# A change to a kernel

A Trainium2 kernel in raw Bass. Each change is traced through the code before it is run; then its result is given, and at the end why.

## The inputs

From the reference program:

~~~python
kernel_name = 'mk_seq_preln_d1_jaxref_r4_a006e2'
~~~

The reference program's inputs, by name, type and shape:

~~~text
L0_attn_x: float32 [2, 2048, 256]
L0_attn_wq: float32 [256, 256]
L0_attn_bq: float32 [256]
L0_attn_wk: float32 [256, 256]
L0_attn_bk: float32 [256]
L0_attn_wv: float32 [256, 256]
L0_attn_bv: float32 [256]
L0_attn_wo: float32 [256, 256]
L0_attn_bo: float32 [256]
L0_attn_w3d: float32 [3, 256]
L0_attn_b3d: float32 [3]
L0_ffn_gate_w: float32 [8, 256]
L0_ffn_gate_bias: float32 [8]
L0_ffn_w1: float32 [8, 256, 256]
L0_ffn_w3: float32 [8, 256, 256]
L0_ffn_w2: float32 [8, 256, 256]
L0_ffn_sw1: float32 [512, 256]
L0_ffn_sw3: float32 [512, 256]
L0_ffn_sw2: float32 [256, 512]
~~~

## The kernel

This version passes the check below. Parts that the changes do not touch are left out, as marked.

~~~python
import concourse.bass as bass
from concourse import mybir
from contextlib import ExitStack
P = 128
NB, S, D = 2, 2048, 256
NT = NB * S // P
TB = S // P
GT = 4
GB = TB // GT
KC = D // P
NX, TOPK = 8, 2
XW = D + NX
# ... lines 13 to 24 left out
NE = 8
# ... lines 26 to 52 left out
def attention_and_experts(nc, x, wv, bv, woT, bo, w3dT, b3d, gateT, gate_bias, wT, sw13T, sw2T, out):
# ... lines 54 to 59 left out
    outer = ExitStack()
    X = outer.enter_context(nc.sbuf_tensor("X", [P, NT, XW], f32))
    st1 = outer.enter_context(nc.sbuf_tensor("st1", [P, NT, 6], f32))
    mv1 = outer.enter_context(nc.sbuf_tensor("mv1", [P, NT, 2], f32))
    ident = outer.enter_context(nc.sbuf_tensor("ident", [P, P], f32))
    eps_col = outer.enter_context(nc.sbuf_tensor("eps_col", [P, 1], f32))
    std1 = outer.enter_context(nc.sbuf_tensor("std1", [P, NT], f32))
    rstd1 = outer.enter_context(nc.sbuf_tensor("rstd1", [P, NT], f32))
    table = outer.enter_context(nc.sbuf_tensor("table", [P, 1], f32))
    before = outer.enter_context(nc.sbuf_tensor("before", [P, P], bf16))
    ones_b = outer.enter_context(nc.sbuf_tensor("ones_b", [P, P], bf16))
    one8 = outer.enter_context(nc.sbuf_tensor("one8", [P, NX], f32))
    keep = outer.enter_context(nc.sbuf_tensor("keep", [P, NX, NT], f32))
    rank = outer.enter_context(nc.sbuf_tensor("rank", [P, NX], f32))
    tile_id = outer.enter_context(nc.sbuf_tensor("tile_id", [P, NSLOT], f32))
    gbias = outer.enter_context(nc.sbuf_tensor("gbias", [P, NX], f32))
    with ExitStack() as first:
        XT_hi = first.enter_context(nc.sbuf_tensor("XT_hi", [P, 2, KC, GT * P], f32r))
        XT_lo = first.enter_context(nc.sbuf_tensor("XT_lo", [P, 2, KC, GT * P], f32r))
    with ExitStack() as first:
        QT = first.enter_context(nc.sbuf_tensor("QT", [P, S], f32r))
        KTh = first.enter_context(nc.sbuf_tensor("KTh", [P, S], f32r))
        KTl = first.enter_context(nc.sbuf_tensor("KTl", [P, S], f32r))
    def whole_and_low(name, shape):
        with nc.sbuf_tensor(name + "_raw", shape, f32) as raw:
            pass
        return raw, outer.enter_context(nc.sbuf_tensor(name + "_lo", shape, f32r))
    sw13_hi = outer.enter_context(nc.sbuf_tensor("sw13_hi", [P, KC, 2 * NS], f32r))
    sw13_raw, sw13_lo = whole_and_low("sw13", [P, KC, 2 * NS])
    sw2_hi = outer.enter_context(nc.sbuf_tensor("sw2_hi", [P, MC, D], f32r))
    sw2_raw, sw2_lo = whole_and_low("sw2", [P, MC, D])
    with ExitStack() as first:
        XN = first.enter_context(nc.sbuf_tensor("XN2", [P, 2, GT, D], f32))
        XT2_hi = first.enter_context(nc.sbuf_tensor("XT2_hi", [P, 2, KC, GT * P], f32r))
        XT2_lo = first.enter_context(nc.sbuf_tensor("XT2_lo", [P, 2, KC, GT * P], f32r))
    with ExitStack() as first:
        def of_choice(name, shape, dt=f32):
            return first.enter_context(nc.sbuf_tensor(name, shape, dt))
        of_choice("ahead_of_choice", [P, N_AT])
        logit = of_choice("logit", [P, NT, NX])
        score = of_choice("score", [P, NT, NX])
        pick = [of_choice(f"pick{k}", [P, NT, NX]) for k in range(TOPK)]
        tmp = of_choice("tmp", [P, NT, NX])
        biased = of_choice("biased", [P, NT, NX])
# ... lines 104 to 114 stand in the diff
        wst = sb("wst", [P, KC, 6])
        wmv = sb("wmv", [P, KC, 2])
        M_hi = sb("M_hi", [P, KC, MW], f32r)
        M_lo = sb("M_lo", [P, KC, MW], f32r)
        bv_col = sb("bv_col", [P, 2, KC])
        bo_all = sb("bo_all", [P, D])
        b3_all = sb("b3_all", [P, 3])
        shift = sb("shift", [P, XW])
        w3_sq = sb("w3_sq", [P, KC, 3])
        reach = sb("reach", [P, 3])
        most = sb("most", [P, 2])
        part = sb("part", [P, 2])
        blank = sb("blank", [P, RW])
        no_row = sb("no_row", [P, NSLOT])
        one_zero = sb("one_zero", [P, TB, 2])
        st = sb("st", [P, TB, 6])
        mv = sb("mv", [P, TB, 2])
        std = sb("std", [P, TB])
        rstd = sb("rstd", [P, TB])
        VO = sb("VO", [P, TB, VW], f32r)
        pos = sb("pos", [P, TB, 3])
        pmax = sb("pmax", [P, 1])
        pbits = sb("pbits", [P, 1], i32)
        magic = sb("magic", [P, 1])
        hsum = sb("hsum", [P, TB, 3])
        l = sb("l", [P, TB, 3])
        terms = sb("terms", [P, TB, 9])
        t3 = sb("t3", [P, TB, 3])
        t3b = sb("t3b", [P, TB, 3])
        nrm = sb("nrm", [P, TB, 2])
        nrm2 = sb("nrm2", [P, TB, 2, 2])
        rden = sb("rden", [P, GT])
        with ExitStack() as first:
            def early(name, shape):
                return first.enter_context(nc.sbuf_tensor(name, shape, f32))
            wv_raw = early("wv_raw", [P, KC, D])
            woT_raw = early("woT_raw", [P, KC, D])
            FQ = early("FQ", [P, TB, P // KR, KR])
            FK = early("FK", [P, TB, P // KR, KR])
            wo_raw = early("wo_raw", [P, KC, D])
            bv_all = early("bv_all", [P, 2, KC, P])
# ... lines 156 to 162 stand in the diff
        wo_ps, w3_ps, wog_ps = bank[2], bank[3][:, 0:PW], bank[3][:, 16:16 + KC * NX]
        P_ps = bank[4][:, 0:GT * PW].rearrange("p (t c) -> p t c", t=GT)
        F_ps = bank[4:8]
        O_ps = (bank[4:8], bank[0:4])
        Q_ps = bank[0:4]
        N_ps = bank[4:8]
        s_x = [sem(f"s_x_group{g}") for g in range(GB)]
        s_zero = sem("s_zero")
        s_wv = sem("s_wv")
        s_wo = sem("s_wo")
        s_w3 = sem("s_w3")
        s_bcol = sem("s_bcol")
        s_b3 = sem("s_b3")
        s_bo = sem("s_bo")
        s_wst = sem("s_wst")
        s_wmv = sem("s_wmv")
        s_wot = sem("s_wot")
        s_wor = sem("s_wor")
        s_wog = sem("s_wog")
        s_wogr = sem("s_wogr")
        s_xg = sem("s_xg")
        s_st1 = sem("s_st1")
        s_mv1 = sem("s_mv1")
        s_xn0 = sem("s_xn0")
        s_t0 = sem("s_t0")
        s_h0 = sem("s_h0")
        s_lgc = sem("s_lgc")
        s_w = [sem(f"s_w{k}") for k in range(2)]
        s_shi = sem("s_shi")
        s_gate = sem("s_gate")
        s_std0 = sem("s_std0")
        s_rstd0 = sem("s_rstd0")
        s_re = sem("s_re")
        s_ex0 = sem("s_ex0")
        s_const2 = sem("s_const2")
        s_wc = sem("s_wc")
        s_w3m = sem("s_w3m")
        s_w3c = sem("s_w3c")
        s_Mps = sem("s_Mps")
        s_const = sem("s_const")
        s_cps = sem("s_cps")
        s_bv = sem("s_bv")
        s_shift = sem("s_shift")
        s_xc = sem("s_xc")
        s_chi = sem("s_chi")
        s_M = sem("s_M")
        s_st = sem("s_st")
        s_mv = sem("s_mv")
        s_std = sem("s_std")
        s_rstd = sem("s_rstd")
        s_T = sem("s_T")
        s_xth = sem("s_xth")
        s_xtl = sem("s_xtl")
        s_vps = [sem(f"s_vps{i}") for i in range(2)]
# ... lines 217 to 226 left out
        s_part = sem("s_part")
        s_magic = sem("s_magic")
        s_fka = sem("s_fka")
        s_ft = sem("s_ft")
        s_fr = sem("s_fr")
        s_frd = sem("s_frd")
        s_q = sem("s_q")
        s_e2 = sem("s_e2")
        s_diag = sem("s_diag")
        s_dist = sem("s_dist")
        s_exp = sem("s_exp")
        s_eh = sem("s_eh")
        s_eh_act = sem("s_eh_act")
        s_el = sem("s_el")
        s_eb = sem("s_eb")
        s_acc = sem("s_acc")
        s_rd = sem("s_rd")
        s_x1 = sem("s_x1")
        def shared_piece(w):
            n = 2 * KC
            if w < n:
# ... lines 248 to 254 stand in the diff
            q0 = max(P * kt, GT * P * Q)
            w = GT * P * (Q + 1) - q0
            at = off(kt) + q0 - P * kt
            return E[:, at:at + w], q0, w
        blocks = [(Q, kt) for Q in range(GB) for kt in range(GT * Q + GT)]
        NBLK = len(blocks)
        halves = [range(0, GB // 2), range(GB // 2, GB)]
        sq_blocks = [(Q, kt) for half in halves for kt in range(GT * half[-1] + GT)
                     for Q in range(max(kt // GT, half[0]), half[-1] + 1)]
        N_HI_POOL = blocks.index((halves[1][0], 0))
        AHEAD = 3
        N_STAT = NBLK - 6 - TB
        N_EX0 = 21
        NROW = sum(GT * half[-1] + GT for half in halves)
        TURNS = [("Q", 0), ("K", 0), ("Q", 1), ("K", 1), ("Q", 2), ("Q", 3), ("K", 2), ("K", 3)]
        N_FIRST = 3
        BY_DVE = (0, 2)
        def copied_by_act(n):
            return sum(2 if TURNS[m][0] == "K" else 1 for m in range(n) if m not in BY_DVE)
        def copied_by_dve(n):
            return sum(m in BY_DVE for m in range(n))
# ... lines 276 to 280 left out
        @block.sync
        def _(sp):
            for b in range(NB):
                for g in range(GB):
                    n = b * GB + g
                    if b > 0:
                        sp.wait_ge(s_x[g], 16 * b)
                    sp.dma_start(X[:, n * GT:(n + 1) * GT, 0:D], x_v[:, n * GT:(n + 1) * GT, :]).then_inc(s_x[g], 16)
            sp.dma_start(gbias[:, :], gate_bias.rearrange("(a n) -> a n", a=1).to_broadcast([P, NX]))\
              .then_inc(s_gate, 16)
            sp.wait_ge(s_const, 11)
            for i in range(0, NSLOT, 9):
                w = min(9, NSLOT - i)
                sp.dma_start(xs_p[:, i:i + w, :], blank[:, :].unsqueeze(1).to_broadcast([P, w, RW]))\
                  .then_inc(s_zero, 16)
            sp.wait_ge(s_zero, 128)
            sp.dma_start(xs_p[:, :, HOME:HOME + 1], no_row[:, :].unsqueeze(2), allow_slow_non_contiguous=True)\
              .then_inc(s_zero, 16)
            sp.wait_ge(s_zero, 144)
            sp.wait_ge(s_q, NB * NBLK)
            sp.dma_start(sw13_raw[:, :, :], sw13T.rearrange("(c p) n -> p c n", p=P)).then_inc(s_w[0], 16)
            sp.dma_start(sw2_raw[:, :, :], sw2T.rearrange("(c p) n -> p c n", p=P)).then_inc(s_w[1], 16)
        @block.gpsimd
        def _(pool):
# ... lines 305 to 318 left out
            for b in range(NB):
                if b > 0:
                    pool.wait_ge(s_eb, b * NBLK + NE)
# ... lines 322 to 338 left out
                def diagonal(kt):
                    blk = E[:, off(kt):off(kt) + P]
                    pool.wait_ge(s_e2, b * NBLK + sq_blocks.index((kt // GT, kt)) + 1 + NQ)
# ... lines 342 to 346 left out
                def high_part(n):
                    blk, _, w = block_of(*blocks[n])
                    pool.wait_ge(s_exp, b * NBLK + n + 1)
                    pool.wait_ge(s_eb, b * NBLK + n + 1)
                    pool.tensor_copy(E_hi[:, n % NE, 0:w], blk).then_inc(s_eh, 1)
# ... lines 352 to 377 left out
                for n in range(NE):
# ... lines 379 to 381 left out
                for n in range(NE, N_HI_POOL):
# ... lines 383 to 396 left out
        @block.scalar
        def _(act):
# ... lines 399 to 409 left out
            for b in range(NB):
# ... lines 411 to 414 left out
                def group_hi(g):
                    for c in range(KC):
                        act.wait_ge(s_T, KC * (b * GB + g) + c + 1)
                        act.activation(XT_hi[:, g % 2, c, :], T_ps[g % 2][c][:, :], ACT.Copy).then_inc(s_xth, 1)
# ... lines 419 to 434 left out
                for g in range(GB):
# ... lines 436 to 440 left out
                    if b == 0 and g == 1:
                        act.wait_ge(s_cps, 1)
                        act.wait_ge(s_rps, 1)
                        act.activation(shift[:, :], bank[6][:, 0:XW], ACT.Copy).then_inc(s_c, 1)
# ... lines 445 to 482 left out
                def high_part(n):
                    blk, _, w = block_of(*blocks[n])
                    act.wait_ge(s_exp, b * NBLK + n + 1)
                    act.wait_ge(s_eb, b * NBLK + n + 1)
                    act.activation(E_hi[:, n % NE, 0:w], blk, ACT.Copy).then_inc(s_eh_act, 1)
                def shared_hi(w):
                    raw, hi, _ = shared_piece(w)
                    act.wait_ge(s_w[w // (2 * KC)], 16)
                    act.activation(hi, raw, ACT.Copy).then_inc(s_shi, 1)
                rows = n = 0
                for half in halves:
                    for kt in range(GT * half[-1] + GT):
# ... lines 495 to 497 left out
                        act.wait_ge(s_e2, b * NBLK + sq_blocks.index((half[-1], kt)) + 1 + NQ)
# ... lines 499 to 501 left out
                    if b + 1 == NB and rows == NROW:
                        act.wait_ge(s_mv1, TB)
# ... lines 504 to 506 left out
                    for Q in half:
                        for kt in range(GT * Q + GT):
                            blk = block_of(Q, kt)[0]
                            act.activation(blk, blk, ACT.Exp, scale=-SCALE).then_inc(s_exp, 1)
                            if n - AHEAD >= N_HI_POOL:
                                high_part(n - AHEAD)
                            if b + 1 == NB and n == N_EX0:
                                act.wait_ge(s_re, 3)
                                act.activation(tmp[:, 0:TB, :], logit[:, 0:TB, :], ACT.Exp).then_inc(s_ex0, 1)
                            if b + 1 == NB and n >= NBLK - AHEAD:
                                shared_hi(n - (NBLK - AHEAD))
                            n += 1
                for n in range(NBLK - AHEAD, NBLK):
                    high_part(n)
                    if b + 1 == NB:
                        shared_hi(n - NBLK + 2 * AHEAD)
            act.activation(table[:, :], eps_col[:, :], ACT.Sqrt)
            for G in range(2):
                for c in range(KC):
                    act.wait_ge(s_t0, KC * G + c + 1)
                    act.activation(XT2_hi[:, G, c, :], N_ps[KC * G + c][:, :], ACT.Copy).then_inc(s_h0, 1)
        @block.vector
        def _(dve):
# ... lines 530 to 532 left out
            dve.sem_inc(s_x1, 2 * GT)
# ... lines 534 to 553 left out
            def aggregate(t):
                dve.wait_ge(s_st1, t + 1)
                dve.bn_aggr(mv1[:, t, :], st1[:, t, :]).then_inc(s_mv1, 1)
            def group_lo(b, g):
                for c in range(KC):
                    dve.wait_ge(s_xth, KC * (b * GB + g) + c + 1)
                    dve.tensor_tensor(XT_lo[:, g % 2, c, :], T_ps[g % 2][c][:, :],
                                      XT_hi[:, g % 2, c, :].bitcast(f32), ALU.subtract).then_inc(s_xtl, 1)
# ... lines 562 to 569 left out
            for c in range(KC):
                dve.wait_ge(s_wmv, c + 1)
                dve.tensor_scalar(wv_raw[:, c, :], wv_raw[:, c, :], wmv[:, c, 0:1], None, ALU.subtract)\
# ... lines 573 to 578 left out
            dve.tensor_tensor(w3_raw[:, :, :], w3_raw[:, :, :],
                              w3_ps.unsqueeze(1).to_broadcast([P, KC, PW]), ALU.subtract).then_inc(s_w3c, 1)
# ... lines 581 to 584 left out
            dve.tensor_tensor(M_lo[:, :, XW:MW], w3_raw[:, :, :], M_hi[:, :, XW:MW].bitcast(f32), ALU.subtract)\
# ... lines 586 to 589 left out
            for c in range(KC):
                dve.wait_ge(s_chi, c + 1)
                dve.tensor_tensor(M_lo[:, c, 0:XW], M_ps[c][:, 0:XW], M_hi[:, c, 0:XW].bitcast(f32), ALU.subtract)\
# ... lines 593 to 608 left out
            for b in range(NB):
                def value_lo(g, j):
                    t = g * GT + j
                    dve.wait_ge(s_voh, b * TB + t + 1)
                    dve.scalar_tensor_tensor(out=VO[:, t, XW + 2:VW], in0=V_ps[j][:, 0:XW], scalar=rstd[:, t:t + 1],
                                             in1=VO[:, t, 0:XW].bitcast(f32), op0=ALU.mult,
                                             op1=ALU.subtract).then_inc(s_vol, 1)
# ... lines 616 to 654 left out
                put(dve.tensor_scalar(h, hsum[:, :, :], magic[:, 0:1], None, ALU.subtract))
                assert step[0] == N_H
                after(2)
                put(dve.tensor_tensor(l[:, :, :], pos[:, :, :], h, ALU.subtract))
# ... lines 659 to 665 left out
                put(dve.tensor_tensor(ll, l[:, :, :], lh, ALU.subtract))
# ... lines 667 to 680 left out
                put(dve.tensor_tensor(nrm2[:, :, :, 1], nrm[:, :, :], nrm2[:, :, :, 0], ALU.subtract))
# ... lines 682 to 692 left out
                def split_lo(n):
# ... lines 694 to 696 left out
                    else:
                        dve.wait_ge(s_eh_act, (b + 1) * (NBLK - N_HI_POOL) + n + 1 - NBLK)
                    dve.tensor_tensor(E_lo[:, n % NE, 0:w], blk, E_hi[:, n % NE, 0:w].bitcast(f32),
                                      ALU.subtract).then_inc(s_el, 1)
                if b + 1 == NB:
                    aggregate(TB - 1)
                for n, (Q, kt) in enumerate(sq_blocks):
                    blk, _, w = block_of(Q, kt)
                    if n >= NBLK - N_LO:
                        split_lo(n - (NBLK - N_LO))
                    dve.wait_ge(s_q, b * NBLK + n + 1)
                    dve.tensor_scalar(blk, Q_ps[n % NQ][:, 0:w], 0.0, None, ALU.max).then_inc(s_e2, 1)
                def finish(Q, j):
# ... lines 710 to 713 left out
                    else:
                        dve.wait_ge(s_eb, b * NBLK + blocks.index((Q, GT * Q + j)) + 1 + NE)
# ... lines 716 to 720 left out
                    dve.scalar_tensor_tensor(out=wide_tile(X, t), in0=O_ps[Q % 2][j][:, 0:XW], scalar=rden[:, j:j + 1],
                                             in1=wide_tile(X, t), op0=ALU.mult, op1=ALU.add).then_inc(s_x1, 1)
                    dve.wait_ge(s_x1, t + 1 + 2 * GT)
# ... lines 724 to 741 left out
                def choice_of_batch0(n):
# ... lines 743 to 748 left out
                    if n == 17:
                        done(dve.tensor_reduce(red[:, 0:TB], L, AX.X, ALU.max))
                        done(dve.tensor_tensor(L, L, over_e(red), ALU.subtract))
# ... lines 752 to 762 left out
                    if n == 27:
                        first_of(0)
                    if n == 28:
                        done(dve.tensor_tensor(PK[0], over_t(rank), over_e(red2), ALU.is_equal))
                        done(dve.tensor_scalar(X[:, 0:TB, FIRST], red2[:, 0:TB], -1.0, float(NX), ALU.mult, ALU.add))
                        done(dve.scalar_tensor_tensor(out=BI, in0=PK[0], scalar=-3.0e38, in1=BI,
                                                      op0=ALU.mult, op1=ALU.add))
                    if n == 29:
                        highest(1)
                    if n == 30:
                        first_of(1)
                    if n == 31:
                        done(dve.tensor_tensor(PK[1], over_t(rank), over_e(red2), ALU.is_equal))
                        done(dve.tensor_tensor(CH, PK[0], PK[1], ALU.add))
                    if n == 32:
                        done(dve.tensor_tensor(TM, PK[1], SC, ALU.mult))
                        done(dve.tensor_reduce(X[:, 0:TB, W1], TM, AX.X, ALU.add))
                    if n == 33:
                        done(dve.tensor_tensor(TM, PK[0], SC, ALU.mult))
                        done(dve.tensor_reduce(X[:, 0:TB, DW], TM, AX.X, ALU.add))
                    if n == 34:
                        done(dve.tensor_tensor(X[:, 0:TB, DW], X[:, 0:TB, DW], X[:, 0:TB, W1], ALU.subtract))
                def shared_lo(w):
                    raw, hi, lo = shared_piece(w)
                    dve.wait_ge(s_shi, w + 1)
                    dve.tensor_tensor(lo, raw, hi.bitcast(f32), ALU.subtract)
                def group_xn(G):
                    for t in range(G * GT, G * GT + GT):
                        dve.tensor_scalar(XN[:, G, t % GT, :], tile_of(X, t), mv1[:, t, 0:1], rstd1[:, t:t + 1],
                                          ALU.subtract, ALU.mult).then_inc(s_xn0, 1)
                def turned_lo(G):
                    for c in range(KC):
                        dve.wait_ge(s_h0, KC * G + c + 1)
                        dve.tensor_tensor(XT2_lo[:, G, c, :], N_ps[KC * G + c][:, :],
                                          XT2_hi[:, G, c, :].bitcast(f32), ALU.subtract)
                dve.wait_ge(s_lgc, b + 1)
                for n, (Q, kt) in enumerate(blocks):
                    if n >= N_LO:
                        split_lo(n)
                    if b + 1 == NB:
                        choice_of_batch0(n)
                        if n >= NBLK - AHEAD:
                            shared_lo(n - (NBLK - AHEAD))
                        if n == NBLK - 4:
                            group_xn(0)
                    if b + 1 < NB and 0 <= n - N_STAT <= TB:
                        statistics(b + 1, n - N_STAT)
                    if Q > 0 and kt < GT - 1:
                        finish(Q - 1, kt)
                        if kt == GT - 2:
                            finish(Q - 1, kt + 1)
                if b + 1 == NB:
                    group_xn(1)
                    for w in range(AHEAD, 2 * AHEAD):
                        shared_lo(w)
                    turned_lo(0)
                for j in range(GT):
                    finish(GB - 1, j)
                    if b + 1 < NB and j == 1:
                        group_lo(b + 1, 0)
                    if b + 1 == NB and j == 1:
                        turned_lo(1)
                if b + 1 < NB:
                    over_std(b + 1, 0, GB)
            aggregate(NT - 1)
        @block.tensor
        def _(pe):
            pe.sem_inc(s_eb, NE)
            pe.wait_ge(s_const, 11)
            def group_transpose(b, g):
                G = b * GB + g
                pe.wait_ge(s_x[g], 16 * b + 16)
                for c in range(KC):
                    pe.wait_ge(s_xtl, KC * G + c + 1)
                    for j in range(GT):
                        mm = pe.transpose(T_ps[g % 2][c][:, j * P:(j + 1) * P],
                                          X[:, G * GT + j, c * P:(c + 1) * P], ident[:, :])
                    mm.then_inc(s_T, 1)
            def positions(b):
# ... lines 842 to 844 left out
                for j in range(GT):
                    tok = slice(j * P, (j + 1) * P)
                    for c in range(KC):
                        hi, lo = XT_hi[:, g % 2, c, tok], XT_lo[:, g % 2, c, tok]
                        pe.matmul(P_ps[:, j, :], hi, M_hi[:, c, XW:MW], start=(c == 0), stop=False)
                        pe.matmul(P_ps[:, j, :], hi, M_lo[:, c, XW:MW], start=False, stop=False)
                        mm = pe.matmul(P_ps[:, j, :], lo, M_hi[:, c, XW:MW], start=False, stop=(c == KC - 1))
                mm.then_inc(s_pps, 1)
            def values(b, g, tiles):
                G = b * GB + g
                pe.wait_ge(s_xtl, KC * G + 3 * KC)
                for j in tiles:
# ... lines 857 to 860 left out
                    for c in range(KC):
                        hi, lo = XT_hi[:, g % 2, c, tok], XT_lo[:, g % 2, c, tok]
                        pe.matmul(out, hi, M_hi[:, c, 0:w], start=(c == 0), stop=False)
                        pe.matmul(out, hi, M_lo[:, c, 0:w], start=False, stop=False)
                        mm = pe.matmul(out, lo, M_hi[:, c, 0:w], start=False, stop=(c == KC - 1))
# ... lines 866 to 911 left out
            for b in range(NB):
                for g in range(GB):
# ... lines 914 to 927 left out
                    elif g == 0:
                        group_transpose(b, 1)
                        for j in range(GT):
                            pe.wait_ge(s_x1, b * TB + GT + j + 1)
# ... lines 932 to 956 left out
                for n, (Q, kt) in enumerate(sq_blocks):
# ... lines 958 to 962 left out
                    pe.wait_ge(s_e2, b * NBLK + n + 1)
# ... lines 964 to 969 left out
                for n, (Q, kt) in enumerate(blocks):
                    if b + 1 < NB and n == NBLK - 1:
                        pe.wait_ge(s_x1, b * TB + 2 * GT + GT * (GB - 1))
                        group_transpose(b + 1, 0)
                    if b + 1 == NB and n in (NBLK - 6, NBLK - 3):
                        G = 0 if n == NBLK - 6 else 1
                        pe.wait_ge(s_x1, b * TB + 2 * GT + GT * (GB - 1))
# ... lines 977 to 980 left out
                                                  XN[:, G, j, c * P:(c + 1) * P], ident[:, :])
                            mm.then_inc(s_t0, 1)
                    pe.wait_ge(s_el, b * NBLK + n + 1)
                    if (Q, kt) == (1, 0):
                        pe.wait_ge(s_e2, (b + 1) * NBLK + NQ)
                    q0 = max(kt, GT * Q)
                    for qt in range(q0, GT * Q + GT):
                        j = qt - GT * Q
                        if kt == 0:
                            pe.wait_ge(s_x1, b * TB + GT * Q + j + 1)
                        cols = slice((qt - q0) * P, (qt - q0 + 1) * P)
                        pe.matmul(O_ps[Q % 2][j][:, 0:XW + 2], E_hi[:, n % NE, cols], VO[:, kt, 0:XW + 2],
                                  start=(kt == 0), stop=False)
                        pe.matmul(O_ps[Q % 2][j][:, 0:XW], E_hi[:, n % NE, cols], VO[:, kt, XW + 2:VW],
                                  start=False, stop=False)
                        mm = pe.matmul(O_ps[Q % 2][j][:, 0:XW + 2], E_lo[:, n % NE, cols], VO[:, kt, 0:XW + 2],
                                       start=False, stop=(kt == qt))
                        if kt == qt and j < GT - 1:
                            mm.then_inc(s_acc, 1)
                    mm.then_inc(s_eb, 1)
    with ExitStack() as ctx:
# ... lines 1002 to 1008 stand in the diff
            first.enter_context(nc.sbuf_tensor("rows_turned", [P, 3, 2 * KC * GT * P], f32))
            sg = first.enter_context(nc.sbuf_tensor("sg", [P, 2, GT * P], f32))
            h_hi = first.enter_context(nc.sbuf_tensor("h_hi", [P, 2, GT * P], f32r))
            with nc.sbuf_tensor("hf", [P, 2, GT * P], f32) as hf:
                pass
            h_lo = first.enter_context(nc.sbuf_tensor("h_lo", [P, 2, GT * P], f32r))
        XS = sb("XS", [P, 4, RW])
        XSN = sb("XSN", [P, 2, D])
        sr = sb("sr", [P, 2, D])
        hr = sb("hr", [P, 2, D])
        is_first = sb("is_first", [P, NSLOT])
        back = sb("back", [P, NSLOT])
        home = sb("home", [P, NSLOT])
        by_weight = sb("by_weight", [P, NSLOT])
        sb("rest", [P, 3272])
        sb("rest1", [P, 2 * GT * P])
        hT_hi = sb("hT_hi", [P, 2, KC, P], f32r)
        hT_lo = sb("hT_lo", [P, 2, KC, P], f32r)
        XST_hi = sb("XST_hi", [P, 2, KC, P], f32r)
        XST_lo = sb("XST_lo", [P, 2, KC, P], f32r)
        with nc.sbuf_tensor("ZT0", [P, GT, D], f32) as ZT0:
            pass
        ZT = [ZT0]
        YS = sb("YS", [P, NYS, D])
        slot_e = sb("slot_e", [P, NT, NX])
        total = sb("total", [P, NX, NT])
        upto = sb("upto", [P, NX, NT])
        passed = sb("passed", [P, NSLOT, NX])
        to_row = sb("to_row", [P, NSLOT], u32)
        slot = [sb(f"slot{k}", [P, NT], u32) for k in range(TOPK)]
        n_i = sb("n_i", [P, NX], i32)
        n_j = sb("n_j", [P, NX], i32)
        n_f = sb("n_f", [P, NX])
        ends = sb("ends", [P, NX])
        base = sb("base", [P, NX])
        which = sb("which", [P, NSLOT])
        expert = sb("expert", [P, NSLOT], i32)
        with nc.sbuf_tensor("W_hi", [P, KC, NX, 3 * D], f32r) as W_hi:
            with nc.sbuf_tensor("W_raw", [P, KC, NX, 3 * D], f32) as W_raw:
                pass
            with nc.sbuf_tensor("W_lo", [P, KC, NX, 3 * D], f32r) as W_lo:
                pass
        YG = sb("YG", [P, NT, TOPK, D])
# ... lines 1052 to 1058 stand in the diff
        s_home = sem("f_home")
        s_std = sem("f_std")
        s_rstd = sem("f_rstd")
        s_xn = sem("f_xn")
        s_T = sem("f_T")
        s_xth = sem("f_xth")
        s_xtl = sem("f_xtl")
        s_g = sem("f_g")
        s_u = sem("f_u")
        s_sg = sem("f_sg")
        s_hf = sem("f_hf")
        s_hh = sem("f_hh")
        s_hl = sem("f_hl")
        s_hu = sem("f_hu")
        s_z = sem("f_z")
        s_zf = sem("f_zf")
        s_za = sem("f_za")
        s_r = sem("f_r")
        s_ex = sem("f_ex")
        s_cnt = sem("f_cnt")
        s_slot = sem("f_slot")
        s_sc = [sem(f"f_sc{g}") for g in range(NG)]
        s_cols = sem("f_cols")
        s_sel = sem("f_sel")
        s_sn = sem("f_sn")
        s_wr = sem("f_wr")
# ... lines 1085 to 1099 left out
        s_yg = [sem(f"f_yg{g}") for g in range(NG)]
        s_meta = sem("f_meta")
        s_mt = sem("f_mt")
        s_y = sem("f_y")
        s_yy = sem("f_yy")
        s_out = sem("f_out")
        N_XTL = KC
        LATE = NSLOT - 4
        N_TURNED = 2
        N_EARLY = 4
        HALF = 6
        def place(G):
            return G % 2 if G < HALF else (G - HALF + 1) % 2
        def rows_of(G):
            return XN_next[:, :, :] if G == HALF else XN[:, place(G), :, :]
        def rows_ahead(n):
            return {2: [0], 3: [1]}.get(n - MC * HALF, [])
        def rows_behind(n):
            return {4: [2], 5: [3], 6: [4], 7: [5]}.get(n - MC * HALF, [])
        def pairs_ahead(n):
            return {5: [3], 6: [4], 7: [5]}.get(n - MC * HALF, [])
        def pairs_behind(n):
# ... lines 1122 to 1128 stand in the diff
                sp.dma_start(W_raw[:, :, e, :], wT[e, :, :].rearrange("(c p) n -> p c n", p=P))\
                  .then_inc(s_wr, 16)
            sp.wait_ge(s_T, KC * HALF)
            for g in range(NG):
                sp.wait_ge(s_sc[g], 16 * TOPK * GT)
            for k in range(4):
                sp.dma_start(XS[:, k, :], xs_p[:, k, :]).then_inc(s_xs[k], 16)
            for i in range(4, NSLOT):
                sp.wait_ge(s_sn, i - 3)
                sp.wait_ge(s_mt, 2 * (i - 3))
                sp.dma_start(XS[:, i % 4, :], xs_p[:, i, :]).then_inc(s_xs[i % 4], 16)
            for v in range(NYS):
                sp.wait_ge(s_yst[v], rows_back(v))
            for g in range(NG):
                for k in range(TOPK):
                    sp.dma_start(YG[:, g * GT:(g + 1) * GT, k, :],
                                 ys_p[:, k * NT + g * GT:k * NT + (g + 1) * GT, :]).then_inc(s_yg[g], 16)
            for g in range(NG):
                for t in range(g * GT, g * GT + GT):
                    if g < NG - 1:
                        sp.wait_ge(s_y, t + 1)
                    else:
                        sp.wait_ge(s_zf, 2 * g + (t - g * GT) // 2 + 1)
                    sp.dma_start(out_v[:, t, :], X[:, t, 0:D]).then_inc(s_out, 16)
            sp.wait_ge(s_out, 16 * NT)
        @block.gpsimd
# ... lines 1155 to 1176 left out
            def meta_of(i):
                row = XS[:, i % 4, :]
                pool.wait_ge(s_xs[i % 4], 16 * (i // 4) + 16)
                pool.wait_ge(s_sel, 2 * i + 2)
                pool.tensor_tensor(home[:, i:i + 1], back[:, i:i + 1], row[:, HOME:HOME + 1], ALU.add).then_inc(s_meta, 1)
                pool.tensor_tensor(by_weight[:, i:i + 1], is_first[:, i:i + 1], row[:, DW:DW + 1], ALU.mult)\
                    .then_inc(s_meta, 1)
                pool.wait_ge(s_meta, 2 * i + 2)
                pool.tensor_copy(to_row[:, i:i + 1], home[:, i:i + 1]).then_inc(s_mt, 1)
                pool.tensor_tensor(by_weight[:, i:i + 1], by_weight[:, i:i + 1], row[:, W1:W1 + 1], ALU.add)\
                    .then_inc(s_mt, 1)
            pool.wait_ge(s_slot, 3)
            for i in range(3):
                meta_of(i)
            for i in range(NSLOT):
                if i + 3 < NSLOT:
                    meta_of(i + 3)
                pool.wait_ge(s_mt, 2 * i + 2)
                pool.wait_ge(s_ys, i + 3)
                pool.indirect_dma_start(out=ys, out_offset=bass.IndirectOffsetOnAxis(ap=to_row[:, i:i + 1], axis=0),
                                        in_=YS[:, i % NYS, :], in_offset=None).then_inc(s_yst[i % NYS], 16)
        @block.scalar
        def _(act):
            act.sem_inc(s_ys, 2)
            act.sem_inc(s_xth, N_TURNED * KC)
            act.activation(std[:, TB:NT], mv[:, TB:NT, 1], ACT.Sqrt, bias=eps_col[:, 0:1]).then_inc(s_std, 1)
            act.activation(table[:, :], eps_col[:, :], ACT.Exp)
            def group_hi(G):
                for c in range(KC):
                    act.wait_ge(s_T, KC * G + c + 1)
                    act.activation(XT_hi[:, place(G), c, :], T_ps[c][:, :], ACT.Copy).then_inc(s_xth, 1)
            def gate_silu(n):
                act.wait_ge(s_g, n + 1)
                if n >= 2:
                    act.wait_ge(s_hf, n - 1)
                act.activation(sg[:, n % 2, :], G_ps[n % 2][:, :], ACT.Silu).then_inc(s_sg, 1)
            def chunk_hi(n):
                act.wait_ge(s_hf, n + 1)
                if n >= 2:
                    act.wait_ge(s_hu, n - 1)
                act.activation(h_hi[:, n % 2, :], hf[:, n % 2, :], ACT.Copy).then_inc(s_hh, 1)
            def shared(groups):
                for G in groups:
                    for n in range(MC * G, MC * G + MC):
                        gate_silu(n)
                        chunk_hi(n)
                        if n % MC == 2 and G + 1 in groups and G + 1 >= N_TURNED:
                            group_hi(G + 1)
                        w = n - MC
                        if w == 0:
# ... lines 1227 to 1233 left out
            def hidden_hi(i, v):
                act.wait_ge(s_hT, i + 1)
                act.activation(hT_hi[:, v, :, :], HT_ps[v][:, 0:D].rearrange("p (c n) -> p c n", c=KC), ACT.Copy)\
                   .then_inc(s_hTh, 1)
            def silu(i, v):
                act.wait_ge(s_s1, i + 1)
                act.activation(sr[:, v, :], S_ps[v][:, 0:D], ACT.Silu).then_inc(s_sr, 1)
            def tokens_hi(i, v):
                act.wait_ge(s_xsT, i + 1)
                act.activation(XST_hi[:, v, :, :], XT_ps[v][:, 0:D].rearrange("p (c n) -> p c n", c=KC), ACT.Copy)\
                   .then_inc(s_xsh, 1)
            def output(i, v):
# ... lines 1246 to 1249 left out
                act.activation(YS[:, i % NYS, :], Y_ps[v][:, 0:D], ACT.Copy, scale=by_weight[:, i:i + 1])\
# ... lines 1251 to 1263 left out
        @block.vector
        def _(dve):
# ... lines 1266 to 1270 left out
            def normalised(out, t):
                return dve.tensor_scalar(out, tile_of(X, t), flat(mv[:, bass.ds(t, 1), 0:1]), rstd[:, bass.ds(t, 1)],
                                         ALU.subtract, ALU.mult)
# ... lines 1274 to 1276 left out
            def group_lo(G):
                for c in range(KC):
                    dve.wait_ge(s_xth, KC * G + c + 1)
                    dve.tensor_tensor(XT_lo[:, place(G), c, :], T_ps[c][:, :], XT_hi[:, place(G), c, :].bitcast(f32),
                                      ALU.subtract).then_inc(s_xtl, 1)
            def hidden_whole(n):
# ... lines 1283 to 1286 left out
                dve.tensor_tensor(hf[:, n % 2, :], U_ps[n % 2][:, :], sg[:, n % 2, :], ALU.mult).then_inc(s_hf, 1)
            def hidden_low(n):
                dve.wait_ge(s_hh, n + 1)
                dve.tensor_tensor(h_lo[:, n % 2, :], hf[:, n % 2, :], h_hi[:, n % 2, :].bitcast(f32),
                                  ALU.subtract).then_inc(s_hl, 1)
# ... lines 1292 to 1308 left out
            done(dve.tensor_tensor(L, L, over_e(red), ALU.subtract))
# ... lines 1310 to 1336 left out
            done(dve.tensor_tensor(X[:, TB:NT, DW], X[:, TB:NT, DW], X[:, TB:NT, W1], ALU.subtract))
# ... lines 1338 to 1349 left out
            done(dve.tensor_tensor(base[:, :], ends[:, :], n_f[:, :], ALU.subtract))
# ... lines 1351 to 1382 left out
            def add_shared(G, z):
# ... lines 1384 to 1387 left out
                if G < N_ASIDE:
                    dve.tensor_copy(ZT[G][:, 2 * z:2 * z + 2, :], Z_ps[z][:, :].rearrange("p (t n) -> p t n", t=2))\
# ... lines 1390 to 1393 left out
                dve.tensor_tensor(xz, xz, Z_ps[z][:, :].rearrange("p (t n) -> p t n", t=2), ALU.add).then_inc(s_zf, 1)
# ... lines 1395 to 1400 left out
            def shared(groups):
                for G in groups:
                    for n in range(MC * G, MC * G + MC):
# ... lines 1404 to 1419 left out
                        if 0 <= w < KC * NX:
                            dve.wait_ge(s_wrh, w + 1)
                            dve.tensor_tensor(W_lo[:, w % KC, w // KC, :], W_raw[:, w % KC, w // KC, :],
                                              W_hi[:, w % KC, w // KC, :].bitcast(f32), ALU.subtract)\
# ... lines 1424 to 1441 left out
            def hidden_lo(i, v):
                dve.wait_ge(s_hTh, i + 1)
                dve.tensor_tensor(hT_lo[:, v, :, :], HT_ps[v][:, 0:D].rearrange("p (c n) -> p c n", c=KC),
                                  hT_hi[:, v, :, :].bitcast(f32), ALU.subtract).then_inc(s_hTl, 1)
            def hidden(i, v):
                dve.wait_ge(s_sr, i + 1)
                dve.tensor_tensor(hr[:, v, :], S_ps[v][:, D:2 * D], sr[:, v, :], ALU.mult).then_inc(s_hr, 1)
            def slot_rows(i):
# ... lines 1450 to 1453 left out
                dve.tensor_scalar(XSN[:, i % 2, :], row[:, 0:D], row[:, MEAN:MEAN + 1], row[:, RSTD:RSTD + 1],
                                  ALU.subtract, ALU.mult).then_inc(s_sn, 1)
# ... lines 1456 to 1459 left out
            def tokens_lo(i, v):
                dve.wait_ge(s_xsh, i + 1)
                dve.tensor_tensor(XST_lo[:, v, :, :], XT_ps[v][:, 0:D].rearrange("p (c n) -> p c n", c=KC),
                                  XST_hi[:, v, :, :].bitcast(f32), ALU.subtract).then_inc(s_xsl, 1)
# ... lines 1464 to 1480 left out
        @block.tensor
        def _(pe):
# ... lines 1483 to 1486 left out
            def group_transpose(G):
                pe.wait_ge(s_xn, GT * G + GT)
                for c in range(KC):
                    pe.wait_ge(s_xtl, N_XTL + KC * (G - 1) + c + 1)
                    for j in range(GT):
                        mm = pe.transpose(T_ps[c][:, j * P:(j + 1) * P], rows_of(G)[:, j, c * P:(c + 1) * P],
                                          ident[:, :])
                    mm.then_inc(s_T, 1)
            def products(n):
# ... lines 1496 to 1499 left out
                for w, bk, s_ready in ((0, G_ps, s_g), (NS, U_ps, s_u)):
# ... lines 1501 to 1505 left out
            def outputs(n):
                G, m = n // MC, n % MC
                pe.wait_ge(s_hl, n + 1)
                for j in range(GT):
# ... lines 1510 to 1512 left out
                    mm = three(Z_ps[j // 2][:, (j % 2) * D:(j % 2 + 1) * D], h_hi[:, n % 2, tok],
# ... lines 1514 to 1523 left out
                        if n == 2:
                            counts()
                        if n == MC * HALF + 1:
                            pe.wait_ge(s_ys, NSLOT + 2)
                        if n > MC * groups[0]:
                            outputs(n - 1)
                        if n == MC * NG - 1:
                            routed_rows(NG - 1)
                        if n % MC == 2 and G + 1 in groups and G + 1 >= N_TURNED:
                            if G + 1 == N_TURNED:
                                pe.wait_ge(s_slot, 1)
                            group_transpose(G + 1)
                outputs(MC * groups[-1] + MC - 1)
            def routed_rows(G):
                pe.wait_ge(s_yg[G], 16 * TOPK)
                for j in range(GT):
                    for k in range(TOPK):
                        pe.matmul(Z_ps[j // 2][:, (j % 2) * D:(j % 2 + 1) * D], ident[:, :], YG[:, G * GT + j, k, :],
                                  start=False, stop=False, skip_group_check=True)
            def counts():
                pe.wait_ge(s_r, N_CHOSEN)
                rhs = chosen[:, :, :].rearrange("p t e -> p (t e)")
                pe.matmul(C_ps[0], before[:, :], rhs, start=True, stop=True)
                pe.matmul(C_ps[1], ones_b[:, :], rhs, start=True, stop=True).then_inc(s_cnt, 1)
            pe.sem_inc(s_T, N_TURNED * KC)
            products(0)
            products(1)
            shared(range(HALF), (0, 1))
            pe.wait_ge(s_slot, 3)
            pe.wait_ge(s_wrl, KC * NX)
            pe.wait_ge(s_zf, 2 * HALF)
            expert_reg = [pe.alloc_register(f"expert{q}") for q in range(4)]
            def load_expert(i, q):
                pe.reg_load(expert_reg[q], expert[0:1, bass.ds(i, 1)])
            def weights(e, lo, hi):
                return [[w[:, c, bass.ds(e, 1), lo:hi].rearrange("p a n -> p (a n)") for w in (W_hi, W_lo)]
                        for c in range(KC)]
            def transpose_tokens(i, v, slot4, k4):
                pe.wait_ge(s_sn, i + 1)
                pe.wait_ge(s_xsl, i + 1)
                for c in range(KC):
                    mm = pe.transpose(XT_ps[v][:, c * P:(c + 1) * P], XSN[:, i % 2, c * P:(c + 1) * P], ident[:, :])
                mm.then_inc(s_xsT, 1)
            def gate_up(i, v, q):
                w = weights(pe.snap(expert_reg[q], min_val=0, max_val=NX - 1), 0, 2 * D)
                pe.wait_ge(s_xsl, i + 3)
                pe.wait_ge(s_hr, i + 1)
                for c in range(KC):
                    mm = three(S_ps[v][:, :], XST_hi[:, v, c, :], XST_lo[:, v, c, :], w[c][0], w[c][1],
                               c == 0, c == KC - 1)
                mm.then_inc(s_s1, 1)
            def transpose_hidden(i, v):
                pe.wait_ge(s_hr, i + 3)
                pe.wait_ge(s_hTl, i + 1)
                for c in range(KC):
                    mm = pe.transpose(HT_ps[v][:, c * P:(c + 1) * P], hr[:, v, c * P:(c + 1) * P], ident[:, :])
                mm.then_inc(s_hT, 1)
            def down(i, v, q):
# ... lines 1582 to 1584 left out
                for c in range(KC):
                    mm = three(Y_ps[v][:, 0:D], hT_hi[:, v, c, :], hT_lo[:, v, c, :], w[c][0], w[c][1],
# ... lines 1587 to 1603 left out
    outer.close()
def kernel(**inputs):
# ... lines 1606 to 1623 left out
    args.append(nc.dram_tensor("out_0_dram", (NB, S, D), f32, kind="ExternalOutput").ap())
# ... lines 1625 to 1627 left out
~~~

## The check

Each version is built for the chip and then run in the instruction-level simulator with its race detector on. The run must end, and the outputs must be finite and agree with the reference within bounds. A version can fail by a data race, a semaphore race, a deadlock, NaN or inf, wrong values, a read of memory that it has not written, or a refusal by the build. The simulator fills memory that was never written with NaN and refuses most reads of bytes that still belong to an earlier tile. The race detector takes semaphore waits and drains, with what follows from them, as order. Queue order serves between TensorE's matmuls and transposes, except in the row-tile case below; on another engine it does not order a compute instruction's write after an earlier compute instruction's read, whatever the distance. It also counts as data races, when nothing orders them, two engines on one PSUM bank and 32-partition quadrant, reads included; two matmuls from different row tiles of one tiling mode into one bank and quadrant; and two Pool instructions in which different Q7 cores both read or both write the same 16 partitions, the cores being counted from each operand's start partition. A wait on an engine's compute instruction covers its earlier compute instructions. Most reads of SBUF or PSUM bytes last written under another tensor's name are refused, padding included.

## Change 1, to the kernel above

~~~diff
--- before.py
+++ after.py
@@ -104,11 +104,13 @@
         chosen = of_choice("chosen", [P, NT, NX], bf16)
         red = of_choice("red", [P, NT])
         red2 = of_choice("red2", [P, NT])
+    bank = [outer.enter_context(nc.psum_tensor(f"bank{i}", [P, 512], f32)) for i in range(8)]
+    block = outer.enter_context(nc.Block())
     with ExitStack() as ctx:
         def sb(name, shape, dt=f32):
             return ctx.enter_context(nc.sbuf_tensor(name, shape, dt))
         def sem(name):
-            return ctx.enter_context(nc.semaphore(name))
+            return outer.enter_context(nc.semaphore(name))
         E = sb("E", [P, TRI])
         w3_raw = sb("w3_raw", [P, KC, PW])
         mean_of = sb("mean_of", [P, P])
@@ -156,7 +158,6 @@
             WoG = early("WoG", [P, KC, NX])
         E_hi = sb("E_hi", [P, NE, 512], f32r)
         E_lo = sb("E_lo", [P, NE, 512], f32r)
-        bank = [ctx.enter_context(nc.psum_tensor(f"a_bank{i}", [P, 512], f32)) for i in range(8)]
         T_ps, V_ps = (bank[4:6], bank[6:8]), bank[0:4]
         M_ps = bank[0:2]
         c_ps, g_ps, reach_ps = bank[6][:, 0:D], bank[6][:, D:XW], bank[6][:, XW:XW + 3]
@@ -248,7 +249,6 @@
                 return [T[:, w // 2, (w % 2) * NS:(w % 2 + 1) * NS] for T in (sw13_raw, sw13_hi, sw13_lo)]
             tiles = slice((w - n) * MC // 2, (w - n + 1) * MC // 2)
             return [T[:, tiles, :] for T in (sw2_raw, sw2_hi, sw2_lo)]
-        block = ctx.enter_context(nc.Block())
         def off(kt):
             return sum(S - P * k for k in range(kt))
         def block_of(Q, kt):
@@ -1002,7 +1002,7 @@
         def sb(name, shape, dt=f32):
             return ctx.enter_context(nc.sbuf_tensor(name, shape, dt))
         def sem(name):
-            return ctx.enter_context(nc.semaphore(name))
+            return outer.enter_context(nc.semaphore(name))
         mv, std, rstd = mv1, std1, rstd1
         XT_hi, XT_lo = XT2_hi, XT2_lo
         with ExitStack() as first:
@@ -1052,7 +1052,6 @@
         sb("W_rest", [P, 2 * KC * NX * 3 * D - NT * TOPK * D])
         ZT.append(sb("ZT1", [P, GT, D]))
         XN_next = ZT[1]
-        bank = [ctx.enter_context(nc.psum_tensor(f"bank{i}", [P, 512], f32)) for i in range(8)]
         C_ps = (bank[1][:, 0:NT * NX], bank[1][:, NT * NX:2 * NT * NX])
         T_ps, G_ps, U_ps, Z_ps = bank[0:2], bank[2:4], bank[4:6], bank[6:8]
         XT_ps, S_ps, HT_ps, Y_ps = bank[0:2], bank[2:4], bank[4:6], bank[6:8]
@@ -1122,7 +1121,6 @@
             return {1: [0], 2: [1], 3: [2]}.get(n - MC * HALF, [])
         def rows_back(v):
             return 16 * len(range(v, NSLOT, NYS))
-        block = ctx.enter_context(nc.Block())
         @block.sync
         def _(sp):
             for e in range(NX):
~~~

### Trace

1. The diff, in order.
- Hunk 1 creates `bank` (8 PSUM tensors of [P, 512]) and one `nc.Block()` on `outer`. It also moves the first part's semaphores to `outer`.
- Hunk 2 drops the first part's `a_bank{i}` tensors; its views now use `bank{i}`.
- Hunk 3 drops the first part's `block`.
- Hunk 4 moves the second part's semaphores to `outer`.
- Hunk 5 drops the second set of `bank{i}`.
- Hunk 6 drops the second `block`, so its five engine bodies attach to the shared one.
- SBUF tensors, shapes and indices stay the same. The SBUF stack `ctx` still closes between the parts, so addresses are reused.

2. Are the PSUM size and names sound? Eight tensors of 512 fp32 are 8 × 2048 = 16384 bytes per partition, all of PSUM, and there is now one set instead of two successive ones. Both parts see the same names, so no name mismatch arises there.

3. Do semaphore names or values collide? The first part uses `s_...` and the second `f_...`, for example `sem("s_T")` and `sem("f_T")`. They are distinct semaphores, each from zero. Both sets now live together. Some definitions are left out, so the total against the 256 on the core, of which some are reserved, cannot be formed.

4. What order existed between the parts? It was the end of the first block and start of the second. With one block, each engine's second body follows its first body on the same queue, and only printed waits order engines against each other. Those boundaries must now be carried by waits.

5. The scalar boundary. The last instructions of the first body wait on `s_t0` and write `XT2_hi` with `s_h0`. The second body begins `act.sem_inc(s_ys, 2)`, `act.sem_inc(s_xth, N_TURNED * KC)`, then `act.activation(std[:, TB:NT], mv[:, TB:NT, 1], ACT.Sqrt, ...)`. Here `mv` is `mv1`, and TB:NT is tiles 16 to 31.

6. Who writes those tiles? The vector engine does, through `aggregate(t)`: `dve.bn_aggr(mv1[:, t, :], ...).then_inc(s_mv1, 1)`. The last is `aggregate(NT - 1)`, tile 31, after the whole batch loop. The scalar wait printed in the first part is `act.wait_ge(s_mv1, TB)`, value 16, which covers tiles 0 to 15 only. Does a later wait cover tile 31? The final scalar waits are `s_t0` up to KC*1+1+1 = 4. Those follow transposes of `XN` group 1, issued at n = NBLK - 3.

7. On the vector queue, `group_xn(1)` precedes `turned_lo(0)`, `finish(GB - 1, j)` for j = 0 to 3, `turned_lo(1)` and `aggregate(31)`. `s_t0` = 4 therefore proves only `group_xn(1)`. `turned_lo(1)` even needs `s_h0` from the scalar's last copies, so the aggregate of tile 31 comes after those copies. Nothing holds the Sqrt until it. This is an unordered read against a write of `mv1[:, 31, :]`, and the read may even come before the first write.

8. The sync boundary. The first body ends with `sp.wait_ge(s_q, NB * NBLK)` and two loads of shared weights. The second begins at once with `sp.dma_start(W_raw[:, :, e, :], ...)` for e = 0 to 7, with no wait in front. `s_q` counts the score blocks only; the value products of batch 1 follow on the tensor engine, reading `E_hi`, `E_lo` and `VO`.

9. Does `W_raw` lie on such bytes? Both contexts start at the same SBUF address.
- `E` takes TRI = 17408 fp32 = 69632 bytes.
- `VO` (about 34 KiB) follows after roughly 10 KiB of small tensors; `E_hi` and `E_lo` (16384 bytes each) come next, near 115 to 150 KiB.
- In the second context some 45 KiB precede `W_hi` (2·8·768·4 = 49152 bytes), and `W_raw` takes the next 49152, near 94 to 143 KiB.

RW and NYS are left out, so the edges are approximate, but the overlap with `VO` and `E_hi` is tens of KiB wide. The DMA writes there while PE still reads, a second and earlier unordered pair.

10. Could the queues save it? A DMA from SP is ordered against PE by semaphores only, and the Trainium skill's "Architecture — The Big Picture" says that engines run in parallel and synchronise only through semaphores. `s_q` does not reach the later reads.

11. Remaining places. The second part's PE `products(0)` has waits in left-out lines, so its order against first-part readers of `bank[2:6]` is not judged. No circular wait is evident: first bodies precede second bodies on every queue.

12. Weighing. The `W_raw` loads overwriting live `VO`/`E_hi` bytes come first in time; the `mv1` read is independent of any layout estimate. A refused read of unwritten or foreign bytes could also surface, but the unordered access is present on every schedule. The forecast is a data race.

Verdict before the run: it fails with a data race (chance of passing: 4 in 100).

### Result

The version failed with a data race.

~~~text
RaceCondition: Single-core race (core 0)
WRITE(W_raw) without proper synchronization with prior op READ(E_hi) which is DVE instruction #386, but this WRITE is only synchronized with DVE instructions through #379. The current op is SDMA packets on HWDGE queue of SP (qSPDynamicHW) engines 0,1,2,3,4,5,6,7,8,9,10,11,12,13,14,15 (#20 on engine 0).
Prior Instruction I-1856 : DVE TensorTensor wait:S[s_eh]>=16 out=[dt.float32r@E_lo_set+1536:[[4096, 128], [1, 128]]] in=[dt.float32@E_set+5760:[[17408, 128], [1, 128]], dt.float32@E_hi_set+1536:[[4096, 128], [1, 128]]] op=AluOpType.subtract  update:S[s_el]++1
Current Instruction I-3917 :  SP DMACopy out=[dt.float32@W_raw_set:[[12288, 128], [6144, 2], [1, 768]]] in=[dt.float32@in_wT_dram_set:[[768, 128], [98304, 2], [1, 768]]] queue=qSPDynamicHW mode=Copy oob_is_err=True cce_op=AluOpType.bypass single_packet=False ant_dge_precooked=True  update:S[f_wr]+=16
~~~

## Why change 1 failed

Another version passed the same check. Against the failing version (the hunks that bear on the fault; 5 others are left out):

~~~diff
--- before.py
+++ after.py
@@ -1123,6 +1125,8 @@
             return 16 * len(range(v, NSLOT, NYS))
         @block.sync
         def _(sp):
+            sp.wait_ge(s_eb, NB * NBLK + NE)
+            sp.wait_ge(s_x1, NB * TB + 2 * GT)
             for e in range(NX):
                 sp.dma_start(W_raw[:, :, e, :], wT[e, :, :].rearrange("(c p) n -> p c n", p=P))\
                   .then_inc(s_wr, 16)
@@ -1197,6 +1201,7 @@
         def _(act):
             act.sem_inc(s_ys, 2)
             act.sem_inc(s_xth, N_TURNED * KC)
+            act.wait_ge(s_mv1, NT)
             act.activation(std[:, TB:NT], mv[:, TB:NT, 1], ACT.Sqrt, bias=eps_col[:, 0:1]).then_inc(s_std, 1)
             act.activation(table[:, :], eps_col[:, :], ACT.Exp)
             def group_hi(G):
~~~

The cause is the removed block boundary. With a single `nc.Block()`, SP runs from its first body straight into `sp.dma_start(W_raw[:, :, e, :], ...)`, and the last wait in front is `sp.wait_ge(s_q, NB * NBLK)`. NBLK is 4+8+12+16 = 40, so that value is 80 and counts score blocks only.

The prior op reads `E` at 5760 and `E_hi` at 1536. 5760 is `off(3)`, 1536 is 3·512, and `s_eh` ≥ 16 is 12+3+1. It is therefore `split_lo(3)` of batch 1, DVE #386. The message says the wait reaches DVE only through #379. `W_raw` reuses bytes of `E_hi`, so its DMA may overwrite them before the split reads them.

In the passing kernel the first part's block and tensors closed before the second part's block began. That protection is inferred from the scopes.

The repair's `sp.wait_ge(s_eb, NB * NBLK + NE)` waits for 88. Apart from the NE added at its start, PE adds each `s_eb` after its `s_el` wait, so all splits and value products are finished. `sp.wait_ge(s_x1, NB * TB + 2 * GT)` waits for 40, the last `finish`. This is a cure.

The deciding rule, on the Trainium skill's "Architecture — The Big Picture", is that engines run in parallel and synchronise only through semaphores. A chip could corrupt `E_hi` as well (not run).

The trace in hindsight. The forecast was right. Step 8 decided it: "`s_q` counts the score blocks only". It named the PE reads; the message names the earlier DVE read of `E_hi`, under the same missing wait.

Step 7 is false in its order, "`finish(GB - 1, j)` for j = 0 to 3, `turned_lo(1)`": `turned_lo(1)` runs at `j == 1`, before `finish` for 2 and 3. Its conclusion stands, since `aggregate(NT - 1)` is still last. That second fault is likely real (not run alone); the passing version closes it with `act.wait_ge(s_mv1, NT)`, value 32.

Step 9 estimated addresses with RW and NYS left out; the message settles the overlap with `E_hi`. Step 11 rested on left-out lines.

To carry over. When two blocks that reuse SBUF addresses are merged into one, check for each engine's first accesses in the second part that a wait covers the last readers and writers of those bytes in the first, DMA issued from SP included.
